# A change to a kernel

A Trainium2 kernel in raw Bass. Each change is traced through the code before it is run; then its result is given, and at the end why.

## The inputs

From the reference program:

~~~python
kernel_name = 'mk_gnn_resnorm_d1_gnn_r32_ce6c53'
~~~

The reference program's inputs, by name, type and shape:

~~~text
x: float32 [3125, 128]
src: int32 [53125]
dst: int32 [53125]
edge_attr_64: float32 [53125, 64]
L0_gnn_u: float32 [1, 4]
L0_gnn_W1: float32 [192, 128]
L0_gnn_b1: float32 [128]
L0_gnn_g1: float32 [128]
L0_gnn_be1: float32 [128]
L0_gnn_W2: float32 [256, 256]
L0_gnn_b2: float32 [256]
L0_gnn_g2: float32 [256]
L0_gnn_be2: float32 [256]
L0_gnn_Wl: float32 [256, 128]
L0_gnn_bl: float32 [128]
~~~

## The kernel

This version passes the check below. Parts that the changes do not touch are left out, as marked.

~~~python
from contextlib import ExitStack
import concourse.bass as bass
from concourse import mybir
F32 = mybir.dt.float32
BF16 = mybir.dt.bfloat16
I32 = mybir.dt.int32
ALU = mybir.AluOpType
ACT = mybir.ActivationFunctionType
AX_X = mybir.AxisListType.X
P = 128
EPS = 1e-5
TINY = 1e-20
TILES = 4
GROUP = TILES * P
U = 4
KEEP = 3
WIN = 64
BEYOND = 64
WIDE = 256
def gnn_kernel(nc, x, src, dst, ea, W1, b1, g1, be1, W2, b2, g2, be2, Wl, bl, out):
    N, F = x.shape
    E, FE = ea.shape
    H2 = W2.shape[1] // P
    NT = 25
    PN = N // NT
    NG = (E + GROUP - 1) // GROUP
    NI = NG // U
    assert F == P and FE * 2 == P and NT * PN == N and NG == NI * U and H2 == 2
    LAST = E - (NG - 1) * GROUP
    LP = LAST // TILES
    LR = LAST - LP * TILES
    PAD = N
    YROWS = 25 * P
    NB = (N + WIDE) // WIDE
    NAGG = NB * WIDE
    assert NAGG >= N + WIN and NI % 2 == 0
    CH = 4 * PN
    CHUNKS = [(c, min(CH, N - c)) for c in range(0, N, CH)]
    NC = len(CHUNKS)
    DVE_MEAN = 2
    DVE_RELU = 6
    BATCH = [(t, min(4, NT - t)) for t in range(0, NT, 4)]
    DVE_NORM = [int(3 <= b < len(BATCH) - 1) for b in range(len(BATCH))]
    POOL_Z = list(range(1, len(BATCH) - 1))
    XLOADS = [BATCH[0:1], BATCH[1:2], BATCH[2:4], BATCH[4:]]
    YSAVES = [BATCH[0:2], BATCH[2:4], BATCH[4:6], BATCH[6:]]
    ytab = nc.dram_tensor("ytab", (YROWS, F), F32, kind="Internal").ap()
    h2x_dram = nc.dram_tensor("h2x_dram", (NT, P, H2 * PN), F32, kind="Internal").ap()
    spill = nc.dram_tensor("spill", (NI, P, TILES * F), F32, kind="Internal").ap()
    rc_dram = nc.dram_tensor("rc_dram", (N,), F32, kind="Internal").ap()
    hot_dram = nc.dram_tensor("hot_dram", (NI, P, U * TILES * WIN), BF16, kind="Internal").ap()
    ctx = ExitStack()
    with ctx:
        def sb(name, shape, dt=F32):
            return ctx.enter_context(nc.sbuf_tensor(name, shape, dt))
        def pb(name, shape):
            return ctx.enter_context(nc.psum_tensor(name, shape, F32))
        def sem(name):
            return ctx.enter_context(nc.semaphore(name))
        GF = TILES * F
        res = sb("res", [P, NI * KEEP * GF])
        work = sb("work", [P, 6, GF])
        away = work[:, 0, :]
# ... lines 64 to 68 left out
        eat = work2[:, 2:4, :]
# ... lines 70 to 72 left out
        agg = sb("agg", [P, NAGG])
# ... lines 74 to 79 left out
        w1e = sb("w1e", [P, 2, F])
        iota = sb("iota", [P, WIN])
# ... lines 82 to 84 left out
        col = sb("col", [P, 24])
# ... lines 86 to 88 left out
        RCN = NI // 2 - 5
        XTP = NT // RCN
        CUTS = [(0, PN // 16 * 16), (PN // 16 * 16, PN)]
        ROWS = [(0, (NG - 1) // 16 * 16), ((NG - 1) // 16 * 16, NG - 1)]
        NODEIN = 16 * ((H2 + len(CUTS)) * (RCN + 1) + 3 + 3 * H2)
        TAB = 16 * (len(CUTS) * len(YSAVES) + 1)
# ... lines 95 to 98 left out
        at = NI * KEEP * GF
        def tail(n):
            nonlocal at
            at -= n
            return res[:, at:at + n]
        xt0 = tail(N)
        xn0 = tail(NT * F)
        ysb = tail(NT * F)
        srow = tail(GROUP)
        drow = tail(GROUP)
        srowf = tail(GROUP)
        drowf = tail(GROUP)
        rowst = tail(4)
# ... lines 112 to 115 left out
        def head(n):
            nonlocal near
            near += n
            return res[:, near - n:near]
# ... lines 120 to 134 left out
        nm3 = head(NT)
        colh = head(16)
        mv2 = head(2 * H2)
        assert H2 * N + NT * F + (H2 + H2 + 1) * P <= 9 * KEEP * GF and near <= (NI - 3) * KEEP * GF
        w2x = agg[:, 0:H2 * P]
        h2x = agg[:, H2 * P:H2 * P + H2 * PN]
        assert NT == NI - 1 and all((i + 1) * KEEP * GF <= NI * KEEP * GF - N + i * PN for i in range(NT))
        psT = [pb(f"psT{i}", [P, 512]) for i in range(2)]
        psH = [pb(f"psH{i}", [P, GF]) for i in range(2)]
        psC = [pb(f"psC{i}", [P, GF]) for i in range(2)]
        psS = pb("psS", [P, 512])
        psX = pb("psX", [P, 512])
        psA = [psH[0], psH[1], psC[0], psC[1]]
        negu = psX[:, 0:F].unsqueeze(1).broadcast_to([P, TILES, F])
        BANK = [psT[0], psT[1], psS] + psA
        s_x = [sem(f"x_loaded{k}") for k in range(len(XLOADS))]
        s_w1x = sem("w1x_loaded")
        s_w = sem("w_loaded")
        s_rowset = sem("rows_preset")
        s_rows = sem("rows_loaded")
        s_cols = sem("cols_loaded")
        s_ident = sem("ident_ready")
        s_pool = sem("pool_chain")
        s_wsgn = sem("w1_signed")
        s_dv = sem("dve_chain")
        s_rowf = sem("rows_as_float")
        s_rowt = sem("rows_turned")
        s_idx = sem("indices_ready")
        s_xps = sem("x_turned_psum")
        s_xt = sem("xt_ready")
        s_yps = sem("y_psum")
        s_ysb = sem("y_ready")
        s_zr = sem("zeros_ready")
        s_tab = sem("table_written")
        x_out = sem("w2_x_copied")
# ... lines 170 to 173 left out
        prod_ready = sem("ea_product_ready")
        gathered = [sem(f"gathered{i}") for i in range(U)]
        h_ready = sem("h_ready")
        sq_ready = sem("sq_ready")
        h_summed = sem("h_summed")
        sq_summed = sem("sq_summed")
        s_folded = sem("sums_folded")
        spilled = sem("spilled")
# ... lines 182 to 190 left out
        slot_passed = sem("slot_passed")
# ... lines 192 to 234 left out
        s_rs = sem("row_rstd")
        s_zo = sem("out_rows_ready")
        s_zod = sem("out_rows_ready_dve")
        s_out = sem("out_written")
        C_SUM, C_G, C_BE, C_B1, C_M, C_Q, C_V, C_SD, C_R, C_S, C_T, C_U, C_AG = range(13)
        k2 = col[:, 14:20]
        def c(i, n=1):
            return col[:, i:i + n]
        def resg(i, q):
            return res[:, bass.ds((i * KEEP + q) * GF, GF)]
        def slot(i, q):
            return resg(i, q) if q < KEEP else away
        def sq_fold(k):
            return sq[:, 0, k * F:(k + 1) * F]
        def tiles(g):
            return g.rearrange("p (j f) -> p j f", j=TILES)
        def first(i, q, back_by):
            return isinstance(i, int) and U * i + q < back_by
        def normalise(act, b, zv, zov):
            t0, n = BATCH[b]
            act.wait_ge(s_ln, b + 1)
            for t in range(t0, t0 + n - DVE_NORM[b]):
                act.activation(zov[:, t, :], zv[:, t, :], ACT.Identity, bias=nm3[0:PN, t:t + 1],
                               scale=rs3[0:PN, t:t + 1]).then_inc(s_zo, 1)
        def counts_out(q):
            q.dma_start(cntc[0:PN, :], cnt[0:1, 0:N]).then_inc(s_cc, 16)
        def counts_to_dram(q):
            q.wait_ge(s_rc, 2)
            q.dma_start(rc_dram.rearrange("(p t) -> p t", t=NT), cntc[0:PN, :]).then_inc(s_rcd, 16)
        def counts_back(q):
            q.wait_ge(s_rcd, 16)
            for part in range(2):
                cut = slice(part * NAGG // 2, min(N, (part + 1) * NAGG // 2))
                q.dma_start(cnt[:, cut], rc_dram[cut].partition_broadcast(P)).then_inc(s_rcb, 16)
        def invert_counts(dve):
            dve.wait_ge(s_cc, 16)
            dve.tensor_scalar(cntc[0:PN, :], cntc[0:PN, :], 1.0, None, ALU.max).then_inc(s_rc, 1)
            dve.wait_ge(s_rc, 1)
            dve.reciprocal(cntc[0:PN, :], cntc[0:PN, :]).then_inc(s_rc, 1)
# ... lines 274 to 319 left out
        def _(sp):
# ... lines 321 to 333 left out
            sp.dma_start(ytab[N:YROWS, :], zeros[0:YROWS - N, :]).then_inc(s_tab, 16)
            def load_ea(i, q):
                if not first(i, q, 2):
                    sp.wait_ge(ea_turned, U * i + q - 1)
                s = ea_loaded[q % 2]
                sp.dma_start(ear[:, q % 2, :],
                             ea[bass.ds((i * U + q) * GROUP, GROUP), :].rearrange(
                                 "(p j) f -> p (j f)", j=TILES)).then_inc(s, 16)
# ... lines 342 to 346 left out
            for part in YSAVES:
                t, n = part[0][0], sum(w for _, w in part)
                done += len(part)
                sp.wait_ge(s_ysb, done)
                for a, b in CUTS:
                    sp.dma_start(yv[a:b, t:t + n, :], ysv[a:b, t:t + n, :]).then_inc(s_tab, 16)
            for q in range(2, U):
                load_ea(0, q)
            for k, v in enumerate((g2, be2, b2)):
                for h in range(H2):
                    sp.dma_start(k2[:, 2 * k + h:2 * k + h + 1],
                                 v[h * P:(h + 1) * P].rearrange("(p a) -> p a", a=1)).then_inc(s_nodein, 16)
            with sp.Fori(1, NI - 1) as i:
                for q in range(U):
                    load_ea(i, q)
            for q in range(U - 1):
                load_ea(NI - 1, q)
            sp.wait_ge(ea_turned, NG - 2)
            sp.wait_ge(s_tab, TAB)
# ... lines 366 to 382 left out
            def load_hot(i, par):
                sp.dma_start((hotb, hotb2)[par][:, :, :].rearrange("p q w -> p (q w)"),
                             hot_dram[bass.ds(i, 1), :, :].rearrange("a p w -> (a p) w")
                             ).then_inc(hot_back[par], 16)
            def load_back(i):
                sp.wait_ge(m_ready, U * i + 1)
                sp.sem_inc(slot_passed, 1)
                sp.wait_ge(reload, 16 * (i + 1))
                sp.sem_inc(slot_passed, 1)
                sp.dma_start(resg(i, 0), spill[bass.ds(i + 1, 1), :, :].rearrange("a p f -> (a p) f")
                             ).then_inc(reload, 16)
            h2v = h2.rearrange("p (h t c) -> p h t c", h=H2, t=NT)
            xnv2 = xn[0:PN, :].rearrange("p (t f) -> p t f", t=NT)
            def load_nodes(k, half):
                for h in range(H2 if half == 0 else 0):
                    sp.dma_start(h2v[:, h, bass.ds(k * XTP, XTP), :],
                                 h2x_dram[bass.ds(k * XTP, XTP), :, h * PN:(h + 1) * PN].rearrange("t p c -> p t c")
                                 ).then_inc(s_nodein, 16)
                if half == 1:
                    for a, b in CUTS:
                        sp.dma_start(xnv2[a:b, bass.ds(k * XTP, XTP), :],
                                     x[bass.ds(k * XTP * PN, XTP * PN), :].rearrange("(t p) f -> p t f", p=PN)[a:b]
                                     ).then_inc(s_nodein, 16)
            def load_rest():
                for h in range(H2):
                    sp.dma_start(h2v[:, h, RCN * XTP:NT, :],
                                 h2x_dram[RCN * XTP:NT, :, h * PN:(h + 1) * PN].rearrange("t p c -> p t c")
                                 ).then_inc(s_nodein, 16)
                for a, b in CUTS:
                    sp.dma_start(xnv2[a:b, RCN * XTP:NT, :],
                                 x[RCN * XTP * PN:N, :].rearrange("(t p) f -> p t f", p=PN)[a:b]).then_inc(s_nodein, 16)
            def load_weights():
                sp.dma_start(w2, W2[F:2 * F, :]).then_inc(s_nodein, 16)
                sp.dma_start(wl.rearrange("p (k c) -> p k c", k=H2), Wl.rearrange("(k p) c -> p k c", k=H2)
                             ).then_inc(s_nodein, 16)
                sp.dma_start(blr[0:PN, :], bl.partition_broadcast(PN)).then_inc(s_nodein, 16)
# ... lines 419 to 425 left out
                def load_step(i, par):
                    sp.wait_ge(hotf_ready, U * (i - 1))
                    sp.sem_inc(slot_passed, 1)
                    load_hot(i, par)
                    load_back(i - 1)
# ... lines 431 to 462 left out
            for b, (t, n) in enumerate(BATCH):
# ... lines 464 to 467 left out
                for c0, c1 in CUTS:
                    sp.dma_start(ov[c0:c1, t:t + n, :], zov[c0:c1, t:t + n, :]).then_inc(s_out, 16)
            sp.wait_ge(s_out, 16 * len(CUTS) * len(BATCH))
        @block.gpsimd
        def _(pool):
            pool.memset(srow.bitcast(I32), PAD)
            pool.memset(drow.bitcast(I32), PAD).then_inc(s_rowset, 1)
            pool.memset(ident[:, :], 0.0).then_inc(s_pool, 1)
            pool.wait_ge(s_pool, 1)
            pool.affine_select(out=ident[:, :], in_=ident[:, :], compare_op=ALU.not_equal, fill=1.0, base=0,
                               pattern=[[-1, P]], channel_multiplier=1).then_inc(s_ident, 1)
            pool.memset(zeros, 0.0).then_inc(s_zr, 1)
            pool.iota(iota[:, :], [[1, WIN]], base=0, channel_multiplier=0,
                      allow_small_or_imprecise_dtypes=True)
            pool.memset(onesb[:, :], 1.0)
            pool.memset(ones[:, :], 1.0)
            pool.memset(epsc[:, :], EPS)
            pool.memset(cnt[:, :], 0.0)
            pool.drain().then_inc(s_set, 1)
            pool.wait_ge(s_tab, TAB)
            pool.wait_ge(s_idx, 1)
            def gather(i, q):
                g = U * i + q
                if g >= U:
                    pool.wait_ge(h_ready, g - U + 1)
                if q == KEEP and i:
                    pool.wait_ge(spilled, 16 * i)
                    pool.wait_ge(sq_ready, g - U + 1)
                    pool.wait_ge(h_summed, g - U + 1)
                if i == NI - 1 and q == 0:
                    pool.wait_ge(cnt_ps, NT)
                rows = res[:, (i * KEEP + q) * GF:(i * KEEP + q + 1) * GF] if q < KEEP else away
                for j in range(TILES):
                    pool.indirect_dma_start(
                        rows[:, j * F:(j + 1) * F], None, ytab,
                        bass.IndirectOffsetOnAxis(ap=srci[:, j, g:g + 1], axis=0)
                    ).then_inc(gathered[q], 16)
            for i in range(NI):
                for q in range(U):
                    gather(i, q)
            def add_window(i, q):
                g = U * i + q
                base = nc.values_load(basei[0:1, bass.ds(g, 1)], engines=(mybir.EngineType.Pool,), min_val=0,
                                      max_val=N, skip_runtime_bounds_check_because="dst holds node numbers")
                pool.wait_ge(wsum_ready, g + 1)
                if not first(i, q, 1):
                    pool.wait_ge(agg_added, g)
                w = agg[:, bass.ds(base, WIN)]
                pool.tensor_tensor(w, w, wsum[:, q, :], ALU.add).then_inc(agg_added, 1)
            wide = pool.value_load(rowi[0:1, 0:1], min_val=0, max_val=N)
            pool.wait_ge(agg_set, 2)
            pool.tensor_scalar(agg[:, :], agg[:, :], c(C_U), -1.0, ALU.mult, ALU.mult).then_inc(agg_set, 1)
            pool.wait_ge(agg_set, 3)
            with pool.If(wide < WIN):
# ... lines 522 to 548 left out
        def _(pe):
            pe.wait_ge(s_ident, 1)
            def turn_lists():
                pe.wait_ge(s_rowf, 2)
                for k, r in enumerate((srowf, drowf)):
                    rv = r[0:NG, :].rearrange("g (p j) -> g j p", j=TILES)
                    for j in range(TILES):
                        last = pe.transpose((psS, psX)[k][:, j * NG:(j + 1) * NG], rv[:, j, :], ident[0:NG, 0:NG])
                    last.then_inc(s_rowt, 1)
                pe.transpose(psT[0][0:1, 0:NG], rowst[0:NG, 0:1], ident[0:NG, 0:NG])
                pe.transpose(psT[1][0:1, 0:NG], rowst[0:NG, 2:3], ident[0:NG, 0:NG]).then_inc(s_rowt, 1)
            xv = xn0[0:PN, :].rearrange("p (t f) -> p t f", t=NT)
            xtv = xt0.rearrange("f (p t) -> f t p", t=NT)
            def turn_x(b):
                t0, n = BATCH[b]
                pe.wait_ge(s_x[next(k for k, part in enumerate(XLOADS) if BATCH[b] in part)], 16 * len(CUTS))
                if b >= 2:
                    pe.wait_ge(s_xt, b - 1)
                for t in range(n):
                    last = pe.transpose(psC[b % 2][:, t * PN:(t + 1) * PN], xv[:, t0 + t, :], ident[0:PN, 0:PN])
                last.then_inc(s_xps, 1)
            LISTS = len(BATCH) - 1
            turn_x(0)
            for b, (t0, n) in enumerate(BATCH):
# ... lines 573 to 579 left out
                if b >= 2:
                    pe.wait_ge(s_ysb, b - 1)
                for t in range(n):
                    last = pe.matmul(psH[b % 2][0:PN, t * F:(t + 1) * F], xtv[:, t0 + t, :], w1x[:, :],
                                     start=True, stop=True)
                last.then_inc(s_yps, 1)
            pe.wait_ge(s_idx, 1)
            pe.wait_ge(s_set, 1)
            pe.wait_ge(s_wsgn, 2)
            def product(i, q):
                g = U * i + q
                pe.wait_ge(ea_loaded[q % 2], 16 * (2 * i + q // 2 + 1) if not (isinstance(i, int) and g == NG - 1)
                           else 16 * (2 * i + q // 2 + 4))
                if not first(i, q, 2):
                    pe.wait_ge(eat_ready, g - 1)
                for b in range(2):
                    pe.transpose(psT[q % 2][:, b * P:(b + 1) * P], ear[:, q % 2, b * P:(b + 1) * P], ident[:, :])
                pe.drain().then_inc(ea_turned, 1)
                pe.wait_ge(eat_ready, g + 1)
                if not first(i, q, 2):
                    pe.wait_ge(h_ready, g - 1)
                for b in range(2):
                    pe.matmul(psH[q % 2][:, b * 2 * F:(b + 1) * 2 * F], eat[:, q % 2, b * P:(b + 1) * P],
                                     w1e[:, :, :].rearrange("p a f -> p (a f)"), start=True, stop=True)
                pe.drain().then_inc(prod_ready, 1)
            def counts(i):
                turned_out = not (isinstance(i, int) and i == NI - 1)
                pe.wait_ge(hotb_ready, U * (i + 1))
                if not (isinstance(i, int) and i == 0):
                    pe.wait_ge(cnt_added, U * i)
                for q in range(U):
                    for j in range(TILES):
                        pe.matmul(psC[0][:, q * WIN:(q + 1) * WIN], onesb[:, :], hotb[:, q, j * WIN:(j + 1) * WIN],
                                  start=(j == 0), stop=(j == TILES - 1))
                for h in range(H2 if turned_out else 0):
                    pe.matmul(psC[0][:, U * WIN + h * PN:U * WIN + (h + 1) * PN], w2x[:, h * P:(h + 1) * P],
                              xt0[:, bass.ds(i * PN, PN)], start=True, stop=True)
                pe.drain().then_inc(cnt_ps, 1)
            def edge_step(i):
                for q in range(U):
                    product(i, q)
                counts(i)
            edge_step(0)
            with pe.Fori(1, NI - 1) as i:
                edge_step(i)
            edge_step(NI - 1)
            for k in range(2):
                pe.wait_ge(s_folded, k + 1)
                last = pe.matmul(psT[0][:, k:k + 1], sq_fold(k), ones[:, :], start=True, stop=True)
            last.then_inc(s_folded, 1)
            pe.wait_ge(s_uin, 1)
            pe.matmul(psX[:, 0:F], work[:, 3, F:2 * F], work[:, 3, 0:F], start=True, stop=True).then_inc(s_ups, 1)
            wide = pe.value_load(rowi[0:1, 0:1], min_val=0, max_val=N)
            def window_sum(i, q):
                g = U * i + q
                pe.wait_ge(m_ready, g + 1)
                pe.wait_ge(hotf_ready, g + 1)
                if not first(i, q, 4):
                    pe.wait_ge(wsum_ready, g - 3)
                for j in range(TILES):
                    n = min(WIN + BEYOND, (TILES - j) * WIN)
                    last = pe.matmul(psA[q][:, 0:n], mx[:, q, j * F:(j + 1) * F], hotf[:, q, j * WIN:j * WIN + n],
                                     start=(j == 0), stop=(j == TILES - 1))
                last.then_inc(summed, 1)
            pe.wait_ge(cnt_added, NG)
            with pe.If(wide < WIN):
# ... lines 646 to 682 left out
            for b, (t0, n) in enumerate(BATCH):
# ... lines 684 to 687 left out
                for t in range(n):
                    o = BANK[b % 4][0:PN, t * F:(t + 1) * F]
                    for h in range(H2):
                        n0 = h * N + (t0 + t) * PN
                        last = pe.matmul(o, h2r[:, n0:n0 + PN], wl[:, h * F:(h + 1) * F], start=(h == 0),
                                         stop=(h == H2 - 1))
                last.then_inc(s_ops, 1)
        @block.scalar
        def _(act):
            act.dma_start(w1x[:, :], W1[0:F, :]).then_inc(s_w1x, 16)
            act.dma_start(gbc, g1.partition_broadcast(P)).then_inc(s_w1x, 16)
            act.wait_ge(s_rowset, 1)
            for r, d in ((srow, src), (drow, dst)):
                for a, b in ROWS:
                    act.dma_start(r[a:b, :].bitcast(I32),
                                  d[a * GROUP:b * GROUP].rearrange("(g e) -> g e", e=GROUP)).then_inc(s_rows, 16)
                act.dma_start(r[NG - 1:NG, 0:LAST].bitcast(I32),
                              d[(NG - 1) * GROUP:E].rearrange("(g e) -> g e", g=1)).then_inc(s_rows, 16)
            for b, (t, n) in enumerate(BATCH):
                act.wait_ge(s_yps, b + 1)
                act.activation(ysb[0:PN, t * F:(t + n) * F], psH[b % 2][0:PN, 0:n * F], ACT.Copy).then_inc(s_ysb, 1)
            def turned(i, q):
                g = U * i + q
                act.wait_ge(ea_turned, g + 1)
                if not first(i, q, 2):
                    act.wait_ge(prod_ready, g - 1)
                act.activation(eat[:, q % 2, :], psT[q % 2][:, 0:2 * P], ACT.Copy).then_inc(eat_ready, 1)
            def squares(i, q):
                g = U * i + q
                act.wait_ge(h_ready, g + 1)
                if q == KEEP:
                    act.dma_start(spill[bass.ds(i, 1), :, :].rearrange("a p f -> (a p) f"), away).then_inc(spilled, 16)
                elif q == KEEP - 1:
                    act.wait_ge(hotb_ready, U * i + U)
                    act.dma_start(hot_dram[bass.ds(i, 1), :, :].rearrange("a p w -> (a p) w"),
                                  hotb[:, :, :].rearrange("p q w -> p (q w)")).then_inc(hot_saved, 16)
                if not first(i, q, 2):
                    act.wait_ge(sq_summed, g - 1)
                act.activation(sq[:, q % 2, :], slot(i, q), ACT.Square).then_inc(sq_ready, 1)
            def x_product_out(i):
                act.wait_ge(cnt_ps, i + 1)
                if not (isinstance(i, int) and i == 0):
                    act.wait_ge(x_saved, 16 * i)
                act.activation(h2x, psC[0][:, U * WIN:U * WIN + H2 * PN], ACT.Copy).then_inc(x_out, 1)
                act.wait_ge(x_out, i + 1)
                act.dma_start(h2x_dram[bass.ds(i, 1), :, :].rearrange("a p c -> (a p) c"), h2x).then_inc(x_saved, 16)
            def edge_step(i):
                for q in range(U):
                    if q < U - 1:
                        turned(i, q + 1)
                    elif not (isinstance(i, int) and i == NI - 1):
                        turned(i + 1, 0)
                    if q == 0 and not (isinstance(i, int) and i == 0):
                        x_product_out(i - 1)
                    squares(i, q)
            act.wait_ge(s_idx, 1)
            turned(0, 0)
            edge_step(0)
            act.wait_ge(s_tab, TAB)
            with act.Fori(1, NI - 1) as i:
                edge_step(i)
            edge_step(NI - 1)
            act.wait_ge(s_bn1, 4)
            act.activation(c(C_SD), c(C_V), ACT.Sqrt).then_inc(s_sqrt1, 1)
            wide = act.value_load(rowi[0:1, 0:1], min_val=0, max_val=N)
            def hot_rows(i, q, par, uses):
                g = U * i + q
                if q == 0:
                    act.wait_ge(hot_back[par], 16 * uses)
                if not first(i, q, 4):
                    act.wait_ge(summed, g - 3)
                act.activation(hotf[:, q, :], (hotb, hotb2)[par][:, q, :], ACT.Copy).then_inc(hotf_ready, 1)
            def window_out(i, q):
                g = U * i + q
                act.wait_ge(summed, g + 1)
                if not first(i, q, 4):
                    act.wait_ge(agg_added, g - 3)
                act.activation(wsum[:, q, :], psA[q][:, 0:WIN], ACT.Copy).then_inc(wsum_ready, 1)
            def spread_step(i, par, uses):
                for q in range(U):
                    hot_rows(i, q, par, uses)
                    if q >= 2:
                        window_out(i, q - 2)
                    elif not (isinstance(i, int) and i == 0):
                        window_out(i - 1, q + 2)
# ... lines 773 to 796 left out
            def relu(n):
                c0, cw = CHUNKS[n]
                for h in range(H2 if n >= DVE_RELU else 1):
                    act.activation(h2r[:, h * N + c0:h * N + c0 + cw], h2[:, h * N + c0:h * N + c0 + cw], ACT.Relu,
                                   bias=colh[:, 12 + h:13 + h], scale=colh[:, 10 + h:11 + h]).then_inc(s_h2r, 1)
# ... lines 802 to 811 left out
        def _(dve):
            chain = [0]
            def link(ins):
                chain[0] += 1
                ins.then_inc(s_dv, 1)
                dve.wait_ge(s_dv, chain[0])
# ... lines 818 to 823 left out
            def turned_x(b):
                t0, n = BATCH[b]
                dve.wait_ge(s_xps, b + 1)
                dve.tensor_copy(xtv[:, t0:t0 + n, :], psC[b % 2][:, 0:n * PN].rearrange("f (t p) -> f t p", t=n)
                                ).then_inc(s_xt, 1)
# ... lines 829 to 853 left out
            def onehot_b(i, q):
                g = U * i + q
                if q == 0 and not (isinstance(i, int) and i == 0):
                    dve.wait_ge(cnt_ps, i)
                    dve.wait_ge(hot_saved, 16 * i)
                dve.tensor_tensor(hotb[:, q, :].rearrange("p (j w) -> p j w", j=TILES),
                                  iota[:, :].unsqueeze(1).broadcast_to([P, TILES, WIN]),
                                  loc[:, :, bass.ds(g, 1)].broadcast_to([P, TILES, WIN]), ALU.is_equal).then_inc(hotb_ready, 1)
            def add_counts(i):
                dve.wait_ge(cnt_ps, i + 1)
                if not (isinstance(i, int) and i == NI - 1):
                    dve.wait_ge(x_out, i + 1)
                for q in range(U):
                    g = U * i + q
                    base = dve.value_load(basei[0:1, bass.ds(g, 1)], min_val=0, max_val=N)
                    if not first(i, q, 1):
                        dve.wait_ge(cnt_added, g)
                    w = cnt[:, bass.ds(base, WIN)]
                    dve.tensor_tensor(w, w, psC[0][:, q * WIN:(q + 1) * WIN], ALU.add).then_inc(cnt_added, 1)
            def make_h(i, q):
                g = U * i + q
                dve.wait_ge(prod_ready, g + 1)
                dve.wait_ge(gathered[q], 64 * (i + 1))
                dve.tensor_tensor(slot(i, q), psH[q % 2][:, :], slot(i, q), ALU.add).then_inc(h_ready, 1)
            def sum_h(i, q):
                g = U * i + q
                dve.wait_ge(h_ready, g + 1)
                if not first(i, q, 1):
                    dve.wait_ge(h_summed, g)
                dve.tensor_tensor(psS[:, :], slot(i, q), psS[:, :], ALU.add).then_inc(h_summed, 1)
            def sum_sq(i, q):
                g = U * i + q
                dve.wait_ge(sq_ready, g + 1)
                if not first(i, q, 1):
                    dve.wait_ge(sq_summed, g)
                dve.tensor_tensor(psX[:, :], sq[:, q % 2, :], psX[:, :], ALU.add).then_inc(sq_summed, 1)
            def fold(k, ps):
                dve.tensor_reduce(sq_fold(k), ps[:, :].rearrange("p (j f) -> p f j", j=TILES), AX_X, ALU.add
                                  ).then_inc(s_folded, 1)
            def edge_step(i):
                for q in range(U):
                    make_h(i, q)
                    if q < U - 1:
                        onehot_b(i, q + 1)
                    elif not (isinstance(i, int) and i == NI - 1):
                        onehot_b(i + 1, 0)
                    sum_h(i, q)
                    if q == 1 and not (isinstance(i, int) and i == 0):
                        add_counts(i - 1)
                    if isinstance(i, int) and U * i + q == NG - 1:
                        dve.wait_ge(h_summed, NG)
                        dve.wait_ge(sq_summed, NG - 1)
                        fold(0, psS)
                    sum_sq(i, q)
                if isinstance(i, int) and i == NI - 1:
                    add_counts(i)
# ... lines 910 to 915 left out
            link(dve.tensor_scalar(c(C_AG), c(C_AG), TINY, None, ALU.max))
            link(dve.reciprocal(c(C_T), c(C_AG)))
            link(dve.tensor_tensor(c(C_T), c(C_T), c(C_BE), ALU.mult))
            onehot_b(0, 0)
            dve.memset(psS[:, :], 0.0)
            dve.memset(psX[:, :], 0.0)
            edge_step(0)
            with dve.Fori(1, NI - 1) as i:
                edge_step(i)
            edge_step(NI - 1)
            def mark_edgeless(half):
                if half == 0:
                    dve.wait_ge(x_saved, 16 * NT)
                cut = slice(half * NAGG // 2, (half + 1) * NAGG // 2)
                dve.tensor_scalar(agg[:, cut], cnt[:, cut], 0.0, None, ALU.is_equal).then_inc(agg_set, 1)
            dve.wait_ge(cnt_added, NG)
            dve.wait_ge(sq_summed, NG)
            fold(1, psX)
            mark_edgeless(0)
            def bn(ins):
                bnc[0] += 1
                ins.then_inc(s_bn1, 1)
                dve.wait_ge(s_bn1, bnc[0])
# ... lines 939 to 956 left out
            def maxes(i, q):
                g = U * i + q
                if not first(i, q, 4):
                    dve.wait_ge(summed, g - 3)
                if q < KEEP:
                    hin = resg(i, q)
                else:
                    dve.wait_ge(reload, 16 * (i + 1))
                    hin = back if isinstance(i, int) and i == 0 else resg(i - 1, 0)
                dve.tensor_tensor(tiles(mx[:, q, :]), tiles(hin), negu, ALU.max).then_inc(m_ready, 1)
            def sum_step(i):
                for q in range(U):
                    maxes(i, q)
# ... lines 970 to 1003 left out
            def b2n(ins):
                bn2[0] += 1
                ins.then_inc(s_bn2, 1)
                dve.wait_ge(s_bn2, bn2[0])
# ... lines 1008 to 1036 left out
            def out_max(b):
                t0, n = BATCH[b]
                dve.wait_ge(s_ops, b + 1)
                dve.tensor_tensor(zv[:, t0:t0 + n, :],
                                  BANK[b % 4][0:PN, 0:n * F].rearrange("p (t f) -> p t f", t=n),
                                  nbl[0:PN, :].unsqueeze(1).broadcast_to([PN, n, F]), ALU.max).then_inc(s_relu, 1)
                if b not in POOL_Z:
                    zb = z[0:PN, t0 * F:(t0 + n) * F]
                    dve.wait_ge(s_relu, b + 1)
                    dve.tensor_tensor(zb, zb, xn[0:PN, t0 * F:(t0 + n) * F], ALU.add).then_inc(s_zd, 1)
            def row_stats(b):
                t0, n = BATCH[b]
                if b in POOL_Z:
                    dve.wait_ge(s_z, POOL_Z.index(b) + 1)
                else:
                    dve.wait_ge(s_zd, b + 1 - sum(k < b for k in POOL_Z))
                for t in range(t0, t0 + n):
                    ins = dve.bn_stats(b3[:, t, :], zv[:, t, :])
                ins.then_inc(s_rst, 1)
            def join_stats(b):
                t0, n = BATCH[b]
                dve.wait_ge(s_rst, b + 1)
                for t in range(t0, t0 + n):
                    ins = dve.bn_aggr(m3[:, t, :], b3[:, t, :])
                ins.then_inc(s_rag, 1)
            def rstd(b):
                t0, n = BATCH[b]
                dve.wait_ge(s_sqrt3, b + 1)
                dve.reciprocal(rs3[0:PN, t0:t0 + n], rs3[0:PN, t0:t0 + n]).then_inc(s_rs, 1)
            def shift(b):
                t0, n = BATCH[b]
                dve.wait_ge(s_rs, b + 1)
                dve.scalar_tensor_tensor(out=nm3[0:PN, t0:t0 + n], in0=m3[:, t0:t0 + n, 0], scalar=-1.0,
                                         in1=rs3[0:PN, t0:t0 + n], op0=ALU.mult, op1=ALU.mult).then_inc(s_ln, 1)
            zov = zo[0:PN, :].rearrange("p (t f) -> p t f", t=NT)
            def norm_last(b):
                t = sum(BATCH[b]) - 1
                if DVE_NORM[b]:
                    dve.wait_ge(s_ln, b + 1)
                    dve.tensor_scalar(zov[:, t, :], zv[:, t, :], rs3[0:PN, t:t + 1], nm3[0:PN, t:t + 1], ALU.mult,
                                      ALU.add).then_inc(s_zod, 1)
            dve.wait_ge(s_bl, 2)
            NBT = len(BATCH)
# ... lines 1080 to 1087 left out
_INS = ['x', 'src', 'dst', 'edge_attr_64', 'L0_gnn_W1', 'L0_gnn_b1', 'L0_gnn_g1', 'L0_gnn_be1', 'L0_gnn_W2',
        'L0_gnn_b2', 'L0_gnn_g2', 'L0_gnn_be2', 'L0_gnn_Wl', 'L0_gnn_bl']
def kernel(**inputs):
# ... lines 1091 to 1095 left out
    for name in _INS:
        a = np.ascontiguousarray(inputs[name])
        arrays[f"in_{name}"] = a
        args.append(nc.dram_tensor(f"in_{name}", a.shape, mybir.dt.from_np(a.dtype), kind="ExternalInput").ap())
    shape = inputs['x'].shape
    args.append(nc.dram_tensor("out_dram", shape, F32, kind="ExternalOutput").ap())
# ... lines 1102 to 1105 left out
~~~

## The check

Each version is built for the chip and then run in the instruction-level simulator with its race detector on. The run must end, and the outputs must be finite and agree with the reference within bounds. A version can fail by a data race, a semaphore race, a deadlock, NaN or inf, wrong values, a read of memory that it has not written, or a refusal by the build. The simulator fills memory that was never written with NaN and refuses most reads of bytes that still belong to an earlier tile.

## Change 1, to the kernel above

~~~diff
--- before.py
+++ after.py
@@ -17,6 +17,9 @@
 WIN = 64
 BEYOND = 64
 WIDE = 256
+PE_FROM, PE_TO = 1, 19
+PE_TILES = 2
+PORTIONS = [(0, 7), (7, 14), (14, 21), (21, 25)]
 def gnn_kernel(nc, x, src, dst, ea, W1, b1, g1, be1, W2, b2, g2, be2, Wl, bl, out):
     N, F = x.shape
     E, FE = ea.shape
@@ -102,6 +105,11 @@
             at -= n
             return res[:, at:at + n]
         xt0 = tail(N)
+        ypart = tail(3 * NT * F // 2).bitcast(BF16).rearrange("p (k t f) -> p k t f", k=3, t=NT)
+        srcb = tail(GROUP).bitcast(I32)
+        srcd = tail(PE_TILES * P // 2).bitcast(BF16)
+        hot3 = tail(4 * PE_TILES * P // 2).bitcast(BF16).rearrange("p (t e) -> p t e", t=4)
+        assert at >= (PE_TO + 1) * KEEP * GF
         xn0 = tail(NT * F)
         ysb = tail(NT * F)
         srow = tail(GROUP)
@@ -138,6 +146,10 @@
         assert H2 * N + NT * F + (H2 + H2 + 1) * P <= 9 * KEEP * GF and near <= (NI - 3) * KEEP * GF
         w2x = agg[:, 0:H2 * P]
         h2x = agg[:, H2 * P:H2 * P + H2 * PN]
+        hot012 = agg[:, GF:GF + 21 * PE_TILES * P // 2].bitcast(BF16).rearrange("p (t e) -> p t e", t=21)
+        assert H2 * P + H2 * PN <= GF and PORTIONS[-1] == (21, NT) and len(PORTIONS) == U
+        def node_hot(t):
+            return hot012[0:PN, t, :] if t < 21 else hot3[0:PN, t - 21, :]
         assert NT == NI - 1 and all((i + 1) * KEEP * GF <= NI * KEEP * GF - N + i * PN for i in range(NT))
         psT = [pb(f"psT{i}", [P, 512]) for i in range(2)]
         psH = [pb(f"psH{i}", [P, GF]) for i in range(2)]
@@ -145,6 +157,7 @@
         psS = pb("psS", [P, 512])
         psX = pb("psX", [P, 512])
         psA = [psH[0], psH[1], psC[0], psC[1]]
+        psG = psC[1][:, 0:PE_TILES * F]
         negu = psX[:, 0:F].unsqueeze(1).broadcast_to([P, TILES, F])
         BANK = [psT[0], psT[1], psS] + psA
         s_x = [sem(f"x_loaded{k}") for k in range(len(XLOADS))]
@@ -160,6 +173,13 @@
         s_rowf = sem("rows_as_float")
         s_rowt = sem("rows_turned")
         s_idx = sem("indices_ready")
+        s_yhi = sem("y_high_part")
+        s_ylow = sem("y_low_parts")
+        src_loaded = sem("src_spread_loaded")
+        src_down = sem("src_less_partition")
+        nodes_hot = sem("node_onehots_ready")
+        nodes_used = sem("node_onehots_used")
+        rows_out = sem("taken_rows_copied")
         s_xps = sem("x_turned_psum")
         s_xt = sem("xt_ready")
         s_yps = sem("y_psum")
@@ -238,6 +258,7 @@
         s_out = sem("out_written")
         C_SUM, C_G, C_BE, C_B1, C_M, C_Q, C_V, C_SD, C_R, C_S, C_T, C_U, C_AG = range(13)
         k2 = col[:, 14:20]
+        down = col[:, 20:21]
         def c(i, n=1):
             return col[:, i:i + n]
         def resg(i, q):
@@ -248,6 +269,12 @@
             return sq[:, 0, k * F:(k + 1) * F]
         def tiles(g):
             return g.rearrange("p (j f) -> p j f", j=TILES)
+        def gathers_in(i):
+            if isinstance(i, int) and i < PE_FROM:
+                return 64 * (i + 1)
+            if isinstance(i, int) and i >= PE_TO:
+                return 16 * (TILES * (i + 1) - PE_TILES * (PE_TO - PE_FROM))
+            return 16 * (TILES - PE_TILES) * (i + 1) + 16 * PE_TILES * PE_FROM
         def first(i, q, back_by):
             return isinstance(i, int) and U * i + q < back_by
         def normalise(act, b, zv, zov):
@@ -350,13 +377,25 @@
                 sp.wait_ge(s_ysb, done)
                 for a, b in CUTS:
                     sp.dma_start(yv[a:b, t:t + n, :], ysv[a:b, t:t + n, :]).then_inc(s_tab, 16)
-            for q in range(2, U):
-                load_ea(0, q)
+            def load_src(i):
+                if not (isinstance(i, int) and i == PE_FROM):
+                    sp.wait_ge(src_down, i - PE_FROM)
+                    sp.sem_inc(slot_passed, 1)
+                sp.dma_start(srcb, src[bass.ds((i * U + U - 1) * GROUP, GROUP)].partition_broadcast(P)
+                             ).then_inc(src_loaded, 16)
+            load_ea(0, 2)
+            load_src(PE_FROM)
+            load_ea(0, 3)
             for k, v in enumerate((g2, be2, b2)):
                 for h in range(H2):
                     sp.dma_start(k2[:, 2 * k + h:2 * k + h + 1],
                                  v[h * P:(h + 1) * P].rearrange("(p a) -> p a", a=1)).then_inc(s_nodein, 16)
-            with sp.Fori(1, NI - 1) as i:
+            with sp.Fori(PE_FROM, PE_TO - 1) as i:
+                for q in range(U):
+                    load_ea(i, q)
+                    if q == 1:
+                        load_src(i + 1)
+            with sp.Fori(PE_TO - 1, NI - 1) as i:
                 for q in range(U):
                     load_ea(i, q)
             for q in range(U - 1):
@@ -482,6 +521,7 @@
             pool.memset(onesb[:, :], 1.0)
             pool.memset(ones[:, :], 1.0)
             pool.memset(epsc[:, :], EPS)
+            pool.iota(down, [[0, 1]], base=0, channel_multiplier=-NT, allow_small_or_imprecise_dtypes=True)
             pool.memset(cnt[:, :], 0.0)
             pool.drain().then_inc(s_set, 1)
             pool.wait_ge(s_tab, TAB)
@@ -497,7 +537,7 @@
                 if i == NI - 1 and q == 0:
                     pool.wait_ge(cnt_ps, NT)
                 rows = res[:, (i * KEEP + q) * GF:(i * KEEP + q + 1) * GF] if q < KEEP else away
-                for j in range(TILES):
+                for j in range(TILES - PE_TILES if q == U - 1 and PE_FROM <= i < PE_TO else TILES):
                     pool.indirect_dma_start(
                         rows[:, j * F:(j + 1) * F], None, ytab,
                         bass.IndirectOffsetOnAxis(ap=srci[:, j, g:g + 1], axis=0)
@@ -586,8 +626,20 @@
             pe.wait_ge(s_idx, 1)
             pe.wait_ge(s_set, 1)
             pe.wait_ge(s_wsgn, 2)
-            def product(i, q):
+            def take_rows(i, q):
+                n = U * (i - PE_FROM) + q
+                if q == 0:
+                    pe.wait_ge(rows_out, i - PE_FROM + 1)
+                pe.wait_ge(nodes_hot, n + 1)
+                for t in range(*PORTIONS[q]):
+                    for a in range(PE_TILES):
+                        for k in range(3):
+                            last = pe.matmul(psG[:, a * F:(a + 1) * F], node_hot(t)[:, a * P:(a + 1) * P],
+                                             ypart[0:PN, k, t, :], start=(t == 0 and a == 0 and k == 0), stop=False)
+                last.then_inc(nodes_used, 1)
+            def product(i, q, taking):
                 g = U * i + q
+                onto_rows = taking and q == U - 1
                 pe.wait_ge(ea_loaded[q % 2], 16 * (2 * i + q // 2 + 1) if not (isinstance(i, int) and g == NG - 1)
                            else 16 * (2 * i + q // 2 + 4))
                 if not first(i, q, 2):
@@ -595,12 +647,15 @@
                 for b in range(2):
                     pe.transpose(psT[q % 2][:, b * P:(b + 1) * P], ear[:, q % 2, b * P:(b + 1) * P], ident[:, :])
                 pe.drain().then_inc(ea_turned, 1)
+                if onto_rows:
+                    take_rows(i, q)
                 pe.wait_ge(eat_ready, g + 1)
                 if not first(i, q, 2):
                     pe.wait_ge(h_ready, g - 1)
                 for b in range(2):
-                    pe.matmul(psH[q % 2][:, b * 2 * F:(b + 1) * 2 * F], eat[:, q % 2, b * P:(b + 1) * P],
-                                     w1e[:, :, :].rearrange("p a f -> p (a f)"), start=True, stop=True)
+                    pe.matmul(psG if onto_rows and b else psH[q % 2][:, b * 2 * F:(b + 1) * 2 * F],
+                              eat[:, q % 2, b * P:(b + 1) * P], w1e[:, :, :].rearrange("p a f -> p (a f)"),
+                              start=not (onto_rows and b), stop=True)
                 pe.drain().then_inc(prod_ready, 1)
             def counts(i):
                 turned_out = not (isinstance(i, int) and i == NI - 1)
@@ -615,14 +670,20 @@
                     pe.matmul(psC[0][:, U * WIN + h * PN:U * WIN + (h + 1) * PN], w2x[:, h * P:(h + 1) * P],
                               xt0[:, bass.ds(i * PN, PN)], start=True, stop=True)
                 pe.drain().then_inc(cnt_ps, 1)
-            def edge_step(i):
+            def edge_step(i, taking):
                 for q in range(U):
-                    product(i, q)
+                    product(i, q, taking)
+                    if taking and q < U - 1:
+                        take_rows(i, q)
                 counts(i)
-            edge_step(0)
-            with pe.Fori(1, NI - 1) as i:
-                edge_step(i)
-            edge_step(NI - 1)
+            pe.sem_inc(nodes_used, U)
+            edge_step(0, False)
+            pe.wait_ge(s_ylow, 2)
+            with pe.Fori(PE_FROM, PE_TO) as i:
+                edge_step(i, True)
+            with pe.Fori(PE_TO, NI - 1) as i:
+                edge_step(i, False)
+            edge_step(NI - 1, False)
             for k in range(2):
                 pe.wait_ge(s_folded, k + 1)
                 last = pe.matmul(psT[0][:, k:k + 1], sq_fold(k), ones[:, :], start=True, stop=True)
@@ -706,6 +767,9 @@
             for b, (t, n) in enumerate(BATCH):
                 act.wait_ge(s_yps, b + 1)
                 act.activation(ysb[0:PN, t * F:(t + n) * F], psH[b % 2][0:PN, 0:n * F], ACT.Copy).then_inc(s_ysb, 1)
+            act.wait_ge(s_ysb, len(BATCH))
+            act.activation(ypart[0:PN, 0, :, :].rearrange("p t f -> p (t f)"), ysb[0:PN, :], ACT.Copy
+                           ).then_inc(s_yhi, 1)
             def turned(i, q):
                 g = U * i + q
                 act.wait_ge(ea_turned, g + 1)
@@ -731,22 +795,46 @@
                 act.activation(h2x, psC[0][:, U * WIN:U * WIN + H2 * PN], ACT.Copy).then_inc(x_out, 1)
                 act.wait_ge(x_out, i + 1)
                 act.dma_start(h2x_dram[bass.ds(i, 1), :, :].rearrange("a p c -> (a p) c"), h2x).then_inc(x_saved, 16)
-            def edge_step(i):
+            def less_partition(i):
+                act.wait_ge(src_loaded, 16 * (i - PE_FROM + 1))
+                if not (isinstance(i, int) and i == PE_FROM):
+                    act.wait_ge(nodes_hot, U * (i - PE_FROM))
+                act.activation(srcd.rearrange("p (j e) -> p j e", j=PE_TILES),
+                               srcb.rearrange("p (e j) -> p j e", j=TILES)[:, TILES - PE_TILES:TILES, :],
+                               ACT.Identity, bias=down).then_inc(src_down, 1)
+            def rows_taken(i):
+                act.wait_ge(prod_ready, U * (i + 1))
+                act.wait_ge(spilled, 16 * i)
+                act.wait_ge(h_summed, U * i)
+                act.activation(away[:, GF - PE_TILES * F:GF], psG, ACT.Copy).then_inc(rows_out, 1)
+            def edge_step(i, taken, spread):
                 for q in range(U):
+                    if taken and q == U - 1:
+                        rows_taken(i)
                     if q < U - 1:
                         turned(i, q + 1)
                     elif not (isinstance(i, int) and i == NI - 1):
                         turned(i + 1, 0)
                     if q == 0 and not (isinstance(i, int) and i == 0):
                         x_product_out(i - 1)
+                    if isinstance(i, int) and U * i + q == 0:
+                        act.wait_ge(s_ylow, 1)
+                        act.activation(ypart[0:PN, 1, :, :].rearrange("p t f -> p (t f)"), xn0[0:PN, :], ACT.Copy
+                                       ).then_inc(s_yhi, 1)
                     squares(i, q)
+                    if q == 1 and spread:
+                        less_partition(i + 1)
             act.wait_ge(s_idx, 1)
             turned(0, 0)
-            edge_step(0)
+            act.sem_inc(rows_out, 1)
+            edge_step(0, False, True)
             act.wait_ge(s_tab, TAB)
-            with act.Fori(1, NI - 1) as i:
-                edge_step(i)
-            edge_step(NI - 1)
+            with act.Fori(PE_FROM, PE_TO - 1) as i:
+                edge_step(i, True, True)
+            edge_step(PE_TO - 1, True, False)
+            with act.Fori(PE_TO, NI - 1) as i:
+                edge_step(i, False, False)
+            edge_step(NI - 1, False, False)
             act.wait_ge(s_bn1, 4)
             act.activation(c(C_SD), c(C_V), ACT.Sqrt).then_inc(s_sqrt1, 1)
             wide = act.value_load(rowi[0:1, 0:1], min_val=0, max_val=N)
@@ -870,11 +958,23 @@
                         dve.wait_ge(cnt_added, g)
                     w = cnt[:, bass.ds(base, WIN)]
                     dve.tensor_tensor(w, w, psC[0][:, q * WIN:(q + 1) * WIN], ALU.add).then_inc(cnt_added, 1)
-            def make_h(i, q):
+            def make_h(i, q, taken):
                 g = U * i + q
+                n = (TILES - PE_TILES if taken and q == U - 1 else TILES) * F
                 dve.wait_ge(prod_ready, g + 1)
-                dve.wait_ge(gathered[q], 64 * (i + 1))
-                dve.tensor_tensor(slot(i, q), psH[q % 2][:, :], slot(i, q), ALU.add).then_inc(h_ready, 1)
+                dve.wait_ge(gathered[q], gathers_in(i) if q == U - 1 else 64 * (i + 1))
+                if n < GF:
+                    dve.wait_ge(rows_out, i - PE_FROM + 2)
+                dve.tensor_tensor(slot(i, q)[:, 0:n], psH[q % 2][:, 0:n], slot(i, q)[:, 0:n], ALU.add
+                                  ).then_inc(h_ready, 1)
+            def node_onehots(i, q):
+                n = U * (i - PE_FROM) + q
+                if q == 0:
+                    dve.wait_ge(src_down, i - PE_FROM + 1)
+                dve.wait_ge(nodes_used, n + 1)
+                for t in range(*PORTIONS[q]):
+                    last = dve.tensor_scalar(node_hot(t), srcd[0:PN, :], float(t), None, ALU.is_equal)
+                last.then_inc(nodes_hot, 1)
             def sum_h(i, q):
                 g = U * i + q
                 dve.wait_ge(h_ready, g + 1)
@@ -890,9 +990,20 @@
             def fold(k, ps):
                 dve.tensor_reduce(sq_fold(k), ps[:, :].rearrange("p (j f) -> p f j", j=TILES), AX_X, ALU.add
                                   ).then_inc(s_folded, 1)
-            def edge_step(i):
+            def low_part(k):
+                dve.wait_ge(s_yhi, k + 1)
+                dve.tensor_tensor((xn0[0:PN, :], ypart[0:PN, 2, :, :].rearrange("p t f -> p (t f)"))[k],
+                                  (ysb, xn0)[k][0:PN, :], ypart[0:PN, k, :, :].rearrange("p t f -> p (t f)"),
+                                  ALU.subtract).then_inc(s_ylow, 1)
+            def edge_step(i, taken, taking_on):
                 for q in range(U):
-                    make_h(i, q)
+                    make_h(i, q, taken)
+                    if isinstance(i, int) and U * i + q == 0:
+                        low_part(1)
+                    if taken and q < 2:
+                        node_onehots(i, q + 2)
+                    elif taking_on and q >= 2:
+                        node_onehots(i + 1, q - 2)
                     if q < U - 1:
                         onehot_b(i, q + 1)
                     elif not (isinstance(i, int) and i == NI - 1):
@@ -919,10 +1030,14 @@
             onehot_b(0, 0)
             dve.memset(psS[:, :], 0.0)
             dve.memset(psX[:, :], 0.0)
-            edge_step(0)
-            with dve.Fori(1, NI - 1) as i:
-                edge_step(i)
-            edge_step(NI - 1)
+            low_part(0)
+            edge_step(0, False, True)
+            with dve.Fori(PE_FROM, PE_TO - 1) as i:
+                edge_step(i, True, True)
+            edge_step(PE_TO - 1, True, False)
+            with dve.Fori(PE_TO, NI - 1) as i:
+                edge_step(i, False, False)
+            edge_step(NI - 1, False, False)
             def mark_edgeless(half):
                 if half == 0:
                     dve.wait_ge(x_saved, 16 * NT)
~~~

### Trace

1. The diff, hunk by hunk.
 - Constants: PE_FROM, PE_TO = 1, 19; PE_TILES = 2; PORTIONS.
 - Tail of `res`: `ypart`, `srcb`, `srcd`, `hot3`. In `agg`: `hot012`. In PSUM: `psG` = psC[1][:, 0:256].
 - Semaphores: s_yhi, s_ylow, src_loaded, src_down, nodes_hot, nodes_used, rows_out. Column 20 of `col`: `down`.
 - `gathers_in(i)`: new wait counts for gathered[3].
 - SP: `load_src`, split loops. Pool: `iota(down)`, two gathers instead of four at q=3 for i in 1..18.
 - PE: `take_rows`, product onto `psG`, loops split at PE_TO.
 - ACT: y high parts, `less_partition`, `rows_taken`, split loops.
 - DVE: `make_h` narrowed and re-timed, `node_onehots`, `low_part`, split loops.

2. Sizes. `NT == NI - 1` with NT = 25 gives NI = 26, NG = 104; `res` holds 26*3*512 = 39936 words. The new tails take 4800 + 512 + 128 + 512 = 5952. The assertion needs 33984 - N >= 20*1536 = 30720, so N <= 3264. YROWS = 3200 and `ytab[N:YROWS]` is non-empty, so N < 3200 and it holds. `hot012` ends at 512 + 21*128 = 3200 words of `agg`; it fits if NAGG is 3328, which needs N >= 3072. The input list gives x as [3125, 128], so N is 3125 and `hot012` fits.

3. Does a later gather overwrite the new tails too soon? gather(20, 0) writes from word 30720 and waits h_ready >= 77, i.e. make_h(19, 0). The last readers of ypart and hot3 are take_rows(18, 3), which precede prod_ready = 76 and hence h_ready = 76. The last reads of srcb and srcd come earlier. This ordering holds.

4. One-hot values. `srcd` = src - 25p in bf16. The Trainium skill states that ScalarE computes in fp32; integers up to 256 survive the bf16 output, and larger ones cannot round to 0..24. Node = 25p + t agrees with `xt0.rearrange("f (p t) -> f t p")`. The view `(e j)`, tiles 2 and 3, agrees with `rows` for j = 2, 3. Three bf16 parts of y retain nearly fp32 accuracy. The values agree.

5. PSUM accumulation. Only t=0, a=0, k=0 has start=True. The Trainium skill says this clears the written bits of the whole 2 KiB bank in the quadrants written; M = 128 covers all four. The a=1 columns then overwrite on their first matmul, and the product's b=1 (256 columns, start=False) adds. The bank has no other user in this phase: `counts` uses psC[0].

6. rows_out. It starts at 1 by `act.sem_inc(rows_out, 1)`; rows_taken(i) makes it i+1. take_rows(1, 0) waits 1, take_rows(10, 0) waits 10 (rows_taken(9)), take_rows(18, 0) waits 18. make_h(i, 3) waits i+1, which is rows_taken(i). `psG` is therefore never rewritten under ScalarE's read.

7. nodes_used and nodes_hot. With the initial 4, take n leaves n+5; node_onehots n waits n+1, i.e. take n-4, the previous user of that portion. For n=0..3 the initial 4 suffices; for n=40 the wait is 41, reached by take 36; for n=71 it is 72. take_rows n waits nodes_hot n+1. Can this cycle? take_rows(i, 2) needs node_onehots(i, 2), placed after make_h(i, 0); take_rows(i, 3) needs the one after make_h(i, 1). Both need only earlier products. rows_taken(i) waits for product(i, 3), whose turned(i, 3) was issued at q=2. No cycle appears.

8. srcb and srcd. load_src(i) waits src_down >= i-1, after less_partition(i-1). less_partition(i) waits nodes_hot >= 4(i-1), all four portions of i-1. SP issues loads for 1..18 and ACT consumes 18. `down` reaches ACT through s_set, PE's products, then h_ready in squares(0, 1). low_part(0) and low_part(1) follow s_yhi 1 and 2, and PE waits s_ylow 2.

9. Gather counts on gathered[3]. Pool issues 4 DMAs at i=0 (64), 2 at each of i=1..18 (32 each), and 4 again from i=19. Cumulative: i=0: 64; i=1: 96; i=10: 384; i=18: 640; i=19: 704; i=20: 768; i=24: 1024; i=25: 1088.

10. What does `make_h` wait for? `gathers_in(i) if q == U - 1`. The first two branches demand `isinstance(i, int)`. For i=0 it yields 64. Inside `dve.Fori(PE_FROM, PE_TO - 1)` i is a loop variable, so the last line applies: 32(i+1) + 32, giving 96 at i=1 and 384 at i=10, correct. The call with integer 18 gives 640, correct.

11. The loop `with dve.Fori(PE_TO, NI - 1) as i: edge_step(i, False, False)` also passes a loop variable. The branch `i >= PE_TO` is guarded by `isinstance(i, int)`, so it is not taken; the last line is used again. At i=19 the wait is 32*20 + 32 = 672 where 704 is needed; at i=20 it is 704 against 768; at i=24, 832 against 1024. Only integer 25 returns to 16*(104 - 36) = 1088.

12. Does something else order those gathers before make_h? With taken False, n = 512, so `slot(i, q)[:, 0:n]` reads and rewrites all of `away`. The remaining wait is prod_ready, which concerns PE. Pool only waits before issuing; the printed Pool code never waits on gathered. At i=19, 672 - 640 = 32 is two DMAs' worth among four in flight. At i=20 the threshold was already reachable from i=19's gathers, so nothing of i=20 is awaited. The Trainium skill says only a DMA's full count shows its data landed, and that DMAs are not ordered by queue. Thus VectorE can read and write `away` while indirect DMAs still write it.

13. Weighing. From i=19 to 24 the gathers into `away` and make_h(i, 3) have no complete ordering, on every schedule. It could also be reported as a semaphore race, since 672 can be met by increments of any of the four DMAs, but the direct effect is unordered access to `away`. Actual values could come out right if gathers happen to land early, yet the race detector looks at ordering. The forecast is a data race.

Verdict before the run: it fails with a data race (chance of passing: 5 in 100).

### Result

The version failed with a semaphore race.

~~~text
SemaphoreRace: DVE (I-4228) waits for semaphore $139 gathered3 >= 672, which can be met by Pool (I-1574) (incremented it to 656), Pool (I-1577) (incremented it to 672) and also by Pool (I-1580) (incremented it to 688), Pool (I-1583) (incremented it to 704): on hardware the wait may pass after either.
~~~

## Trying a fix

Step 11 found the fault: at i=19 `gathers_in` yields 672 where 704 is needed. Pool's four increments make 656, 672, 688 and 704, so the DVE wait counts two of four unordered DMAs. The formula must follow `taken`, which a loop variable leaves known.

~~~diff
--- before.py
+++ after.py
@@ -270,8 +270,8 @@
         def tiles(g):
             return g.rearrange("p (j f) -> p j f", j=TILES)
-        def gathers_in(i):
+        def gathers_in(i, taken):
             if isinstance(i, int) and i < PE_FROM:
                 return 64 * (i + 1)
-            if isinstance(i, int) and i >= PE_TO:
+            if not taken:
                 return 16 * (TILES * (i + 1) - PE_TILES * (PE_TO - PE_FROM))
             return 16 * (TILES - PE_TILES) * (i + 1) + 16 * PE_TILES * PE_FROM
@@ -963,5 +963,5 @@
                 n = (TILES - PE_TILES if taken and q == U - 1 else TILES) * F
                 dve.wait_ge(prod_ready, g + 1)
-                dve.wait_ge(gathered[q], gathers_in(i) if q == U - 1 else 64 * (i + 1))
+                dve.wait_ge(gathered[q], gathers_in(i, taken) if q == U - 1 else 64 * (i + 1))
                 if n < GF:
                     dve.wait_ge(rows_out, i - PE_FROM + 2)
~~~

The untaken steps now wait for 704 at i=19, 768 at i=20 and 1024 at i=24, each the whole total issued so far. Step 0 keeps 64, the taken steps keep 96 to 640, and step 25 keeps 1088. Pool issues the next gathers only after `h_ready`, so no later increment can stand in. The remaining risk is a fault past i=19 that the stop hid, such as reuse of the moved tails or of `agg`; the printed waits appear to order those. Chance of passing: 88 in 100.

The patched version passed the check.

The run confirms that the patched waits carry no race and that the values agree; the patched version was not run on a chip. The patch cures the fault: each untaken step from `PE_TO` on awaits all its gathers. It gives up no part of the change and adds no more order than `make_h` needs. The tail reuse that the forecast feared caused no failure in this check.

## Why change 1 failed

A semaphore that several unordered DMAs raise says that their data has landed only at their full count, since any of them can make up a smaller one. Before the change, `64 * (i + 1)` was that count for every step, with loop variable or integer alike.

A chip could be harmed too (not run): by the rule that step 12 cites, 672 does not show that all four gathers have landed, and VectorE could read and rewrite `away` while rows still arrive.

The trace in hindsight. Steps 9 to 12 found the fault with the right numbers. Step 13 went wrong in naming the failure: "The forecast is a data race". The unordered access to `away` is real, but the step assumed, without checking, that the access would be reported ahead of the wait. The check lists "a semaphore race" apart from "a data race"; step 13 itself noted that reading and ranked it second. The wait also precedes the `tensor_tensor` in `make_h`, so it is met first.

Step 2's bound for `hot012` is right: NAGG is 3328 only for N of 3072 and more, and a smaller N would miss it. N is 3125 here, so it fits, and the patched version passed.

To carry over. When a count chosen by `isinstance(i, int)` serves a loop split into phases, evaluate it with the loop variable in every phase. A wait is a semaphore race when an increment that it does not count can make up its value in place of one that it counts, and is ordered neither after the wait nor after the increments that it counts; here that was reported, though the buffer is exposed as well.
